# Regrouping the layer-1 hidden blocks over the two MLP PSUM banks of a hand-synchronised DLRM tower, with the semaphore counts that follow

A Trainium2 kernel in raw Bass, reviewed for correctness before it was run.

## The reference

~~~python
import numpy as np
import jax
import jax.numpy as jnp
def _softmax(x, axis=-1):
    return jax.nn.softmax(x, axis=axis)
def _gelu(x):
    return jax.nn.gelu(x, approximate=True)
def _silu(x):
    return jax.nn.silu(x)
def _sigmoid(x):
    return jax.nn.sigmoid(x)
def _layernorm(x, axis=-1, eps=1e-05):
    m = jnp.mean(x, axis=axis, keepdims=True)
    v = jnp.var(x, axis=axis, keepdims=True)
    return (x - m) / jnp.sqrt(v + eps)
def _scatter_add(tgt, idx, src, axis=0):
    return tgt.at[idx].add(src)
def _segment_sum(src, seg, n):
    return jax.ops.segment_sum(src, seg, n)
kernel_name = 'mk_dlrm_tower_d1_rec_r8_502266'
def setup_inputs(seed: int=0):
    np.random.seed(seed)
    _w = jnp.asarray
    def _rec_inputs():
        import jax
        import jax.numpy as jnp
        _tk = jax.random.key(seed)
        ids = jnp.stack([jax.random.randint(jax.random.fold_in(_tk, 200 + f), (512,), 0, v, jnp.int32) for f, v in enumerate([1000, 12500, 1250, 1000, 1000, 1000, 125000, 1000, 1250, 12500, 1250, 1000, 12500, 12500, 12500, 1000, 12500, 1000, 1000, 1000, 12500, 1000, 1250, 1250, 1250, 1250])], axis=1)
        tbl_0 = 0.05 * jax.random.normal(jax.random.fold_in(_tk, 500 + 0), (1000, 128), jnp.float32)
        tbl_1 = 0.05 * jax.random.normal(jax.random.fold_in(_tk, 500 + 1), (12500, 128), jnp.float32)
        tbl_2 = 0.05 * jax.random.normal(jax.random.fold_in(_tk, 500 + 2), (1250, 128), jnp.float32)
        tbl_3 = 0.05 * jax.random.normal(jax.random.fold_in(_tk, 500 + 3), (1000, 128), jnp.float32)
        tbl_4 = 0.05 * jax.random.normal(jax.random.fold_in(_tk, 500 + 4), (1000, 128), jnp.float32)
        tbl_5 = 0.05 * jax.random.normal(jax.random.fold_in(_tk, 500 + 5), (1000, 128), jnp.float32)
        tbl_6 = 0.05 * jax.random.normal(jax.random.fold_in(_tk, 500 + 6), (125000, 128), jnp.float32)
        tbl_7 = 0.05 * jax.random.normal(jax.random.fold_in(_tk, 500 + 7), (1000, 128), jnp.float32)
        tbl_8 = 0.05 * jax.random.normal(jax.random.fold_in(_tk, 500 + 8), (1250, 128), jnp.float32)
        tbl_9 = 0.05 * jax.random.normal(jax.random.fold_in(_tk, 500 + 9), (12500, 128), jnp.float32)
        tbl_10 = 0.05 * jax.random.normal(jax.random.fold_in(_tk, 500 + 10), (1250, 128), jnp.float32)
        tbl_11 = 0.05 * jax.random.normal(jax.random.fold_in(_tk, 500 + 11), (1000, 128), jnp.float32)
        tbl_12 = 0.05 * jax.random.normal(jax.random.fold_in(_tk, 500 + 12), (12500, 128), jnp.float32)
        tbl_13 = 0.05 * jax.random.normal(jax.random.fold_in(_tk, 500 + 13), (12500, 128), jnp.float32)
        tbl_14 = 0.05 * jax.random.normal(jax.random.fold_in(_tk, 500 + 14), (12500, 128), jnp.float32)
        tbl_15 = 0.05 * jax.random.normal(jax.random.fold_in(_tk, 500 + 15), (1000, 128), jnp.float32)
        tbl_16 = 0.05 * jax.random.normal(jax.random.fold_in(_tk, 500 + 16), (12500, 128), jnp.float32)
        tbl_17 = 0.05 * jax.random.normal(jax.random.fold_in(_tk, 500 + 17), (1000, 128), jnp.float32)
        tbl_18 = 0.05 * jax.random.normal(jax.random.fold_in(_tk, 500 + 18), (1000, 128), jnp.float32)
        tbl_19 = 0.05 * jax.random.normal(jax.random.fold_in(_tk, 500 + 19), (1000, 128), jnp.float32)
        tbl_20 = 0.05 * jax.random.normal(jax.random.fold_in(_tk, 500 + 20), (12500, 128), jnp.float32)
        tbl_21 = 0.05 * jax.random.normal(jax.random.fold_in(_tk, 500 + 21), (1000, 128), jnp.float32)
        tbl_22 = 0.05 * jax.random.normal(jax.random.fold_in(_tk, 500 + 22), (1250, 128), jnp.float32)
        tbl_23 = 0.05 * jax.random.normal(jax.random.fold_in(_tk, 500 + 23), (1250, 128), jnp.float32)
        tbl_24 = 0.05 * jax.random.normal(jax.random.fold_in(_tk, 500 + 24), (1250, 128), jnp.float32)
        tbl_25 = 0.05 * jax.random.normal(jax.random.fold_in(_tk, 500 + 25), (1250, 128), jnp.float32)
        _rk = jax.random.fold_in(_tk, 7)
        r_dense_features = -0.000520686 + 1.00062 * jax.random.normal(jax.random.fold_in(_rk, 101), (512, 128), jnp.float32)
        W_top1 = 0.0405887 * jax.random.normal(jax.random.fold_in(_tk, 801), (607, 512), jnp.float32)
        W_top2 = 0.0441942 * jax.random.normal(jax.random.fold_in(_tk, 802), (512, 256), jnp.float32)
        W_top3 = 0.0625 * jax.random.normal(jax.random.fold_in(_tk, 803), (256, 1), jnp.float32)
        b_top1 = jnp.zeros((512,), jnp.float32)
        b_top2 = jnp.zeros((256,), jnp.float32)
        return (r_dense_features, ids, tbl_0, tbl_1, tbl_2, tbl_3, tbl_4, tbl_5, tbl_6, tbl_7, tbl_8, tbl_9, tbl_10, tbl_11, tbl_12, tbl_13, tbl_14, tbl_15, tbl_16, tbl_17, tbl_18, tbl_19, tbl_20, tbl_21, tbl_22, tbl_23, tbl_24, tbl_25, W_top1, b_top1, W_top2, b_top2, W_top3)
    r_dense_features, ids, tbl_0, tbl_1, tbl_2, tbl_3, tbl_4, tbl_5, tbl_6, tbl_7, tbl_8, tbl_9, tbl_10, tbl_11, tbl_12, tbl_13, tbl_14, tbl_15, tbl_16, tbl_17, tbl_18, tbl_19, tbl_20, tbl_21, tbl_22, tbl_23, tbl_24, tbl_25, W_top1, b_top1, W_top2, b_top2, W_top3 = _rec_inputs()
    def _L0_rec_setup():
        import jax, jax.numpy as jnp
        import numpy as np
        B, F, D = (2048, 26, 128)
        key = jax.random.key(seed)
        k1, k2 = jax.random.split(key)
        dense_features = jax.random.normal(k1, (B, D), dtype=jnp.float32)
        sparse_values = jax.random.normal(k2, (B, F, D), dtype=jnp.float32)
        return {'dense_features': dense_features, 'sparse_values': sparse_values}
    _L0_rec_all = _L0_rec_setup()
    _L0_rec_in = {k: v for k, v in _L0_rec_all.items() if k in ()}
    del _L0_rec_all
    return {'r_dense_features': r_dense_features, 'ids': ids, 'tbl_0': tbl_0, 'tbl_1': tbl_1, 'tbl_2': tbl_2, 'tbl_3': tbl_3, 'tbl_4': tbl_4, 'tbl_5': tbl_5, 'tbl_6': tbl_6, 'tbl_7': tbl_7, 'tbl_8': tbl_8, 'tbl_9': tbl_9, 'tbl_10': tbl_10, 'tbl_11': tbl_11, 'tbl_12': tbl_12, 'tbl_13': tbl_13, 'tbl_14': tbl_14, 'tbl_15': tbl_15, 'tbl_16': tbl_16, 'tbl_17': tbl_17, 'tbl_18': tbl_18, 'tbl_19': tbl_19, 'tbl_20': tbl_20, 'tbl_21': tbl_21, 'tbl_22': tbl_22, 'tbl_23': tbl_23, 'tbl_24': tbl_24, 'tbl_25': tbl_25, 'W_top1': W_top1, 'b_top1': b_top1, 'W_top2': W_top2, 'b_top2': b_top2, 'W_top3': W_top3}
def reference(r_dense_features, ids, tbl_0, tbl_1, tbl_2, tbl_3, tbl_4, tbl_5, tbl_6, tbl_7, tbl_8, tbl_9, tbl_10, tbl_11, tbl_12, tbl_13, tbl_14, tbl_15, tbl_16, tbl_17, tbl_18, tbl_19, tbl_20, tbl_21, tbl_22, tbl_23, tbl_24, tbl_25, W_top1, b_top1, W_top2, b_top2, W_top3):
    import jax
    import jax.numpy as jnp
    def _L0_rec_ref(dense_features, sparse_values):
        import jax, jax.numpy as jnp
        import numpy as np
        B, F, D = (2048, 26, 128)
        sd = jnp.einsum('bfd,bd->bf', sparse_values, dense_features)
        ss = jnp.einsum('bfd,bgd->bfg', sparse_values, sparse_values)
        iu, ju = jnp.triu_indices(F, k=1)
        pairs = ss[:, iu, ju]
        return jnp.concatenate([dense_features, sd, pairs], axis=1)
    e = jnp.stack([tbl_0[ids[:, 0]], tbl_1[ids[:, 1]], tbl_2[ids[:, 2]], tbl_3[ids[:, 3]], tbl_4[ids[:, 4]], tbl_5[ids[:, 5]], tbl_6[ids[:, 6]], tbl_7[ids[:, 7]], tbl_8[ids[:, 8]], tbl_9[ids[:, 9]], tbl_10[ids[:, 10]], tbl_11[ids[:, 11]], tbl_12[ids[:, 12]], tbl_13[ids[:, 13]], tbl_14[ids[:, 14]], tbl_15[ids[:, 15]], tbl_16[ids[:, 16]], tbl_17[ids[:, 17]], tbl_18[ids[:, 18]], tbl_19[ids[:, 19]], tbl_20[ids[:, 20]], tbl_21[ids[:, 21]], tbl_22[ids[:, 22]], tbl_23[ids[:, 23]], tbl_24[ids[:, 24]], tbl_25[ids[:, 25]]], axis=1)
    z = _L0_rec_ref(r_dense_features, e)
    z = z.reshape(z.shape[0], -1)
    h = jnp.concatenate([z, r_dense_features], axis=1)
    h = jnp.maximum(h @ W_top1 + b_top1, 0.0)
    h = jnp.maximum(h @ W_top2 + b_top2, 0.0)
    y = h @ W_top3
    return y
_drawn_inputs = setup_inputs
def setup_inputs(seed=0):
    import zlib
    import numpy as np
    out = dict(_drawn_inputs(seed))
    spreads = {'b_top1': (0.0, 0.1), 'b_top2': (0.0, 0.1)}
    factors = {}
    for name, (base, spread) in spreads.items():
        noise = np.random.default_rng([zlib.crc32(name.encode()), seed]).standard_normal(out[name].shape)
        drawn = base * np.exp(spread * noise) if base else spread * noise
        out[name] = jnp.asarray(drawn.astype(out[name].dtype))
    for name, factor in factors.items():
        out[name] = (out[name] * factor).astype(out[name].dtype)
    return out
~~~

## The kernel before

This version failed with a data race:

~~~text
PsumBankConflict: PSUM bank conflict (core 0): Activation READ(mlp0) and the earlier PE WRITE(mlp0) both use PSUM bank 6, partitions 0-31, and nothing orders them: the earlier instruction is PE instruction #302 and engine Activation is only synchronized with PE instructions through #294. Two engines may not access one 2048-byte PSUM bank within the same 32-partition quadrant at the same time, reads included and whether or not their bytes overlap (here partitions 0-127 on PE and 0-127 on Activation): the bank is one single-ported RAM per partition and the hardware does not arbitrate. On trn2 the NEFF runs to completion and NRT reports TRAINIUM_NC_ERROR_TYPE_PSUM_COLLISION (NRT_EXEC_COMPLETED_WITH_ERR, code 1004), a colliding read can return corrupted data and a colliding Activation or DVE write is mostly dropped; measured for every pairing of a PE write, an Activation read or write and a DVE read or write in one block, clean across quadrants and across banks. Order the two with a semaphore wait, or put them on different banks. (neuron-cc's scheduler fences such pairs, in a pass concourse does not run; Tile serializes the accesses to each PSUM bank.)
Prior Instruction I-1385 :  PE Matmult out=[dt.float32@mlp0_set+128:[[512, 128], [1, 128]]] in=[dt.float32@pairs_set+768:[[1792, 128], [1, 128]], dt.float32@wp_set+4352:[[4608, 128], [1, 128]]] start_tensor_calc=False stop_tensor_calc=True tile_size=(128, 128) tile_position=(0, 0)  update:S[layer1_done]++1
[cut]
~~~

~~~python
from contextlib import ExitStack
import concourse.bass as bass
from concourse import mybir
BATCH = 512
FEATURES = 26
DIM = 128
TILE = 128
TILES = BATCH // TILE
HIDDEN1 = 512
HIDDEN2 = 256
SLOT_PITCH = 32
ONEHOT_TABLES = [0, 3, 4, 5, 7, 11, 15]
ONEHOT_ROWS = 1000
ACT_CHUNKS = 1
SLOTS = FEATURES + 1
GATHERED_TABLES = [f for f in range(FEATURES) if f not in ONEHOT_TABLES]
N_ONEHOT = len(ONEHOT_TABLES)
N_GATHERED = len(GATHERED_TABLES)
DENSE_SLOT = N_ONEHOT
FIRST_GATHERED_SLOT = N_ONEHOT + 1
SLOT_FEATURE = ONEHOT_TABLES + [FEATURES] + GATHERED_TABLES
COLUMNS = SLOTS - 1
PAIR_CHUNKS = -(-COLUMNS // 4)
FOLDED_CHUNKS = [2, 4, 5, 6]
FOLDED_WEIGHTS = {2: PAIR_CHUNKS, 4: 4, 5: 5, 6: PAIR_CHUNKS + 1}
WEIGHT_CHUNKS = PAIR_CHUNKS + 2
def place_of(f, k):
    if k < 8:
        return 64 + 16 * (k % 4) + 2 * f + k // 4, PAIR_CHUNKS - 1
    if k < 16:
        return 32 * (k % 4) + 2 * f + k // 4 - 2, 2
    return 32 * (k % 4) + f, k // 4
def dlrm_tower(nc, gather_ids, onehot_ids, onehot_biases, tables, dense_t, w_pairs, w_dense_a, w_dense_b,
               b1, w2, b2, w3, identity, out):
    F32, I32 = mybir.dt.float32, mybir.dt.int32
    F16, F32R = mybir.dt.float16, mybir.dt.float32r
    ALU, ACT = mybir.AluOpType, mybir.ActivationFunctionType
    ROW_CHUNKS = -(-ONEHOT_ROWS // 128)
    DVE_CHUNKS = ROW_CHUNKS - ACT_CHUNKS
    LAST_ROWS = ONEHOT_ROWS - 128 * (ROW_CHUNKS - 1)
    UPPER_BITS = -(1 << 12)
    BATCH_T = 4
    BATCHES = -(-N_GATHERED // BATCH_T)
    BATCH_SIZE = [min(BATCH_T, N_GATHERED - BATCH_T * b) for b in range(BATCHES)]
    GROUP = 4
    DOT_ROWS = (GROUP - 1) * SLOT_PITCH + COLUMNS
    PHASE = 8
    PHASES = TILE // GROUP // PHASE
    FOLDED_TILES = TILES - 1
    WARMING = 64
    CHUNKS1 = HIDDEN1 // 128
    CHUNKS2 = HIDDEN2 // 128
    ctx = ExitStack()
    with ctx:
        def sb(name, shape, dt=F32):
            return ctx.enter_context(nc.sbuf_tensor(name, shape, dt))
        def pb(name, shape):
            return ctx.enter_context(nc.psum_tensor(name, shape, F32))
        def sem(name):
            return ctx.enter_context(nc.semaphore(name))
        gather_idx = sb("gather_idx", [128, TILES, N_GATHERED], I32)
        rows = sb("rows", [128, 2, N_GATHERED, DIM])
        embT = sb("embT", [128, BATCH, SLOT_PITCH])
        pairs = sb("pairs", [128, 2, PAIR_CHUNKS, TILE])
        ident = sb("ident", [128, 128])
        ids_i = sb("ids_i", [128, 2, BATCH], I32)
        ids_h = sb("ids_h", [128, 2, BATCH], F16)
        bias = sb("bias", [128, 2 + ACT_CHUNKS])
        distance = sb("distance", [128, BATCH], F16)
        zeros = sb("zeros", [128, 128], F16)
        table = sb("table", [128, 2, ROW_CHUNKS, DIM])
        masked = sb("masked", [128, 2, ROW_CHUNKS, DIM], I32)
        high = sb("high", [128, 2, ROW_CHUNKS, DIM], F32R)
        low = sb("low", [128, 2, ROW_CHUNKS, DIM], F32R)
        onehot = sb("onehot", [128, 2, ROW_CHUNKS, BATCH], F32R)
        denseT = sb("denseT", [128, BATCH])
        wp = sb("wp", [128, WEIGHT_CHUNKS, HIDDEN1])
        wda = sb("wda", [128, HIDDEN1])
        wdb = sb("wdb", [128, HIDDEN1])
        w2s = sb("w2s", [128, CHUNKS1, HIDDEN2])
        w3s = sb("w3s", [128, CHUNKS2])
        b1s = sb("b1s", [128, CHUNKS1])
        b2s = sb("b2s", [128, CHUNKS2])
        h1 = sb("h1", [128, CHUNKS1, TILE])
        h2 = sb("h2", [128, CHUNKS2, TILE])
        y = sb("y", [1, BATCH])
        turned = [pb(f"turned{i}", [128, BATCH_T, TILE]) for i in range(2)]
        dots = [pb(f"dots{i}", [128, PHASE, 128]) for i in range(2)]
        mlp = [pb(f"mlp{i}", [128, 512]) for i in range(2)]
        selected = [dots[i][:, 0:4, :].rearrange("p a b -> p (a b)") for i in range(2)]
        spread = nc.dram_tensor("spread", (FOLDED_TILES, 2, 128, 2 * TILE), F32, kind="Internal").ap()
        gather_ids_loaded = sem("gather_ids_loaded")
        ident_loaded = sem("ident_loaded")
        bias_loaded = sem("bias_loaded")
        onehot_ids_loaded = [sem(f"onehot_ids_loaded{i}") for i in range(2)]
        table_loaded = [sem(f"table_loaded{i}") for i in range(2)]
        mlp_loaded = sem("mlp_loaded")
        dense_loaded = sem("dense_loaded")
        gathered = [[sem(f"gathered{i}_{b}") for b in range(BATCHES)] for i in range(2)]
        zeros_ready = sem("zeros_ready")
        pad_zeroed = sem("pad_zeroed")
        ids_relative = sem("ids_relative")
        high_ready = sem("high_ready")
        masked_ready = sem("masked_ready")
        low_ready = sem("low_ready")
        onehot_ready = [sem("onehot_ready_act"), sem("onehot_ready_dve")]
        distance_ready = sem("distance_ready")
        table_selected = sem("table_selected")
        table_placed = sem("table_placed")
        slots_ready = sem("slots_ready")
        weights_added = sem("weights_added")
        transposed = sem("transposed")
        batch_placed = [sem("batch_placed_act"), sem("batch_placed_dve")]
        pairs_zeroed = sem("pairs_zeroed")
        dots_done = sem("dots_done")
        dots_copied = [sem("dots_copied_act"), sem("dots_copied_dve")]
        spread_written = sem("spread_written")
        folded = [sem(f"folded{i}") for i in range(2)]
        layer1_done = sem("layer1_done")
        h1_ready = [sem("h1_ready_act"), sem("h1_ready_dve")]
        layer2_done = sem("layer2_done")
        h2_ready = [sem("h2_ready_act"), sem("h2_ready_dve")]
        layer3_done = sem("layer3_done")
        y_ready = sem("y_ready")
        stored = sem("stored")
        PROLOGUE = []
        for i in range(max(N_ONEHOT, BATCHES)):
            if i < N_ONEHOT:
                PROLOGUE.append(("table", 0, i))
            if i < BATCHES:
                PROLOGUE.append(("batch", 0, i))
        def steps(text):
            names = {"D": "dots", "B": "batch", "P": "layer1_dense", "L": "layer1", "M": "layer2", "Y": "layer3"}
            return [(names[w[0]], *map(int, w[1:].split("."))) for w in text.split()]
        STEPS = PROLOGUE + steps("""
            B1.0 B1.1 D0.0 D0.1 D0.2 D0.3 B1.2 B1.3 B1.4 P0.0
            D1.0 D1.1 B2.0 D1.2 D1.3 B2.1 L0.0 M0.0 B2.2 Y0.0 B2.3 B2.4 P1.0
            D2.0 D2.1 B3.0 D2.2 D2.3 L1.0 M1.0 B3.1 Y1.0 B3.2 P2.0 L2.0 B3.3 M2.0 B3.4 Y2.0
            D3.0 D3.1 D3.2 D3.3 P3.0 L3.0 M3.0 Y3.0""")
        def dots_no(t, i):
            return t * PHASES + i
        def batch_no(t, b):
            return t * BATCHES + b
        def batch_placer(n):
            return 0 if n < BATCHES else n % 2
        def placed_by(engine, n):
            return sum(batch_placer(b) == engine for b in range(n))
        MLP_LOADS = [(wda[:, :], w_dense_a), (wdb[:, :], w_dense_b), (b1s[:, :], b1), (b2s[:, :], b2),
                     (w3s[:, :], w3), (w2s[:, :, :], w2)]
        MLP_LOADS += [(wp[:, c, :], w_pairs[:, c, :]) for c in range(WEIGHT_CHUNKS)]
        MLP_LOADED = 16 * len(MLP_LOADS)
        FOLDS = 2
        block = ctx.enter_context(nc.Block())
        @block.sync
        def _(sp):
            sp.dma_start(gather_idx[:, :, :], gather_ids).then_inc(gather_ids_loaded, 16)
            full = 128 * (ROW_CHUNKS - 1)
            for i in range(N_ONEHOT):
                if i >= 2:
                    sp.wait_ge(ids_relative, i - 1)
                sp.dma_start(ids_i[:, i % 2, :], onehot_ids[i:i + 1, :].broadcast_to([128, BATCH])
                             ).then_inc(onehot_ids_loaded[i % 2], 16)
                if i == 0:
                    sp.dma_start(bias[:, :], onehot_biases).then_inc(bias_loaded, 16)
                if i >= 2:
                    sp.wait_ge(low_ready, i - 1)
                sp.dma_start(table[:, i % 2, 0:ROW_CHUNKS - 1, :],
                             tables[ONEHOT_TABLES[i]][0:full, :].rearrange("(c p) d -> p c d", p=128)
                             ).then_inc(table_loaded[i % 2], 16)
                if i == 0:
                    sp.wait_ge(pad_zeroed, 1)
                sp.dma_start(table[0:LAST_ROWS, i % 2, ROW_CHUNKS - 1, :],
                             tables[ONEHOT_TABLES[i]][full:ONEHOT_ROWS, :]).then_inc(table_loaded[i % 2], 16)
                if i == 0:
                    sp.dma_start(ident[:, :], identity).then_inc(ident_loaded, 16)
                if i == 1:
                    sp.dma_start(denseT[:, :], dense_t).then_inc(dense_loaded, 16)
            for dst, src in MLP_LOADS:
                sp.dma_start(dst, src).then_inc(mlp_loaded, 16)
            for t in range(FOLDED_TILES):
                for engine in range(2):
                    sp.wait_ge(dots_copied[engine], dots_no(t + 1, 0))
                sp.dma_start(spread[t].rearrange("h p x -> p h x"),
                             pairs[:, t % 2, 0:4, :].rearrange("p (h c) s -> p h (c s)", h=2)
                             ).then_inc(spread_written, 16)
                sp.wait_ge(spread_written, 16 * (t + 1))
                sp.dma_start(pairs[64:128, t % 2, PAIR_CHUNKS - 1, :],
                             spread[t, 0].rearrange("(r i) (c s) -> r (i c) s", r=4, c=2)[:, 0:16, :]
                             ).then_inc(folded[t % 2], 16)
                sp.dma_start(pairs[:, t % 2, 2, :],
                             spread[t, 1].rearrange("(r i) (c s) -> r (i c) s", r=4, c=2)[:, 0:32, :]
                             ).then_inc(folded[t % 2], 16)
            sp.wait_ge(y_ready, TILES)
            sp.dma_start(out, y[0:1, :]).then_inc(stored, 16)
            sp.wait_ge(stored, 16)
        @block.gpsimd
        def _(pool):
            nc.gpsimd.memset(embT[:, :, SLOTS:SLOT_PITCH], 0.0).then_inc(slots_ready, 1)
            pool.wait_ge(gather_ids_loaded, 16)
            for t in range(TILES):
                for n in range(N_GATHERED):
                    b = n // BATCH_T
                    if t >= 2 and n % BATCH_T == 0:
                        pool.wait_ge(transposed, batch_no(t - 2, b) + 1)
                    pool.indirect_dma_start(
                        out=rows[:, t % 2, n, :], out_offset=None, in_=tables[GATHERED_TABLES[n]][:, :],
                        in_offset=bass.IndirectOffsetOnAxis(ap=gather_idx[:, t, n:n + 1], axis=0),
                    ).then_inc(gathered[t % 2][b], 16)
        def hidden(m):
            return mlp[m % 2][:, (m // 2) * TILE:(m // 2 + 1) * TILE]
        def place_batch(eng, copy, engine, t, b):
            eng.wait_ge(transposed, batch_no(t, b) + 1)
            n, s = BATCH_SIZE[b], FIRST_GATHERED_SLOT + BATCH_T * b
            bank = turned[batch_no(t, b) % 2]
            copy(embT[:, t * TILE:(t + 1) * TILE, s:s + n].rearrange("p b s -> p s b"),
                 bank[:, 0:n, :]).then_inc(batch_placed[engine], 1)
        def copy_dots(eng, copy, engine, t, i):
            n = dots_no(t, i)
            eng.wait_ge(dots_done, n + 1)
            if n == 0:
                eng.wait_ge(pairs_zeroed, 1)
            if t >= 2 and i == 0:
                eng.wait_ge(layer1_done, CHUNKS1 * (t - 1))
            for j in (2 * engine, 2 * engine + 1):
                height = 32 if j < GROUP - 1 else COLUMNS
                block_of_j = dots[n % 2][32 * j:32 * j + height, :, COLUMNS * j:COLUMNS * (j + 1)]
                for r in range(4):
                    chunks = -(-(COLUMNS - r) // 4)
                    s0 = i * PHASE * GROUP + j
                    last = copy(
                        pairs[32 * r:32 * r + height, t % 2, 0:chunks, s0:s0 + (PHASE - 1) * GROUP + 1:GROUP]
                        .rearrange("p c g -> p g c"),
                        block_of_j[:, :, r::4])
            last.then_inc(dots_copied[engine], 1)
        @block.scalar
        def _(act):
            def copy(dst, src):
                return nc.scalar.copy(dst, src)
            def relate_ids(i):
                act.wait_ge(onehot_ids_loaded[i % 2], 16 * (i // 2 + 1))
                if i >= 2:
                    act.wait_ge(onehot_ready[1], DVE_CHUNKS * (i - 1))
                nc.scalar.activation(ids_h[:, i % 2, :], ids_i[:, i % 2, :], ACT.Identity,
                                     bias=bias[:, 0:1]).then_inc(ids_relative, 1)
            def make_onehot(i):
                act.wait_ge(ids_relative, i + 1)
                if i >= 2:
                    act.wait_ge(table_selected, i - 1)
                for n in range(ACT_CHUNKS):
                    m = i * ACT_CHUNKS + n
                    if m >= 1:
                        act.wait_ge(onehot_ready[0], m)
                    nc.scalar.activation(distance[:, :], ids_h[:, i % 2, :], ACT.Abs,
                                         bias=bias[:, 2 + n:3 + n]).then_inc(distance_ready, 1)
                    act.wait_ge(distance_ready, m + 1)
                    nc.scalar.activation(onehot[:, i % 2, DVE_CHUNKS + n, :], distance[:, :], ACT.Relu,
                                         bias=bias[:, 1:2], scale=-1.0).then_inc(onehot_ready[0], 1)
            def split_high(i):
                act.wait_ge(masked_ready, i + 1)
                if i >= 2:
                    act.wait_ge(table_selected, i - 1)
                nc.scalar.copy(high[:, i % 2, :, :], masked[:, i % 2, :, :].bitcast(F32)).then_inc(high_ready, 1)
            def step(kind, t, i):
                if kind == "table":
                    act.wait_ge(table_selected, i + 1)
                    nc.scalar.copy(embT[:, :, i], selected[i % 2][:, :]).then_inc(table_placed, 1)
                elif kind == "batch" and batch_placer(batch_no(t, i)) == 0:
                    place_batch(act, copy, 0, t, i)
                elif kind == "dots":
                    copy_dots(act, copy, 0, t, i)
                elif kind == "layer1":
                    if t == 0:
                        act.wait_ge(mlp_loaded, MLP_LOADED)
                    for m in (0, 2):
                        act.wait_ge(layer1_done, CHUNKS1 * t + m + 1)
                        nc.scalar.activation(h1[:, m, :], hidden(m), ACT.Relu,
                                             bias=b1s[:, m:m + 1]).then_inc(h1_ready[0], 1)
                elif kind == "layer2":
                    act.wait_ge(layer2_done, CHUNKS2 * t + 1)
                    nc.scalar.activation(h2[:, 0, :], mlp[0][:, 0:TILE], ACT.Relu,
                                         bias=b2s[:, 0:1]).then_inc(h2_ready[0], 1)
            act.wait_ge(bias_loaded, 16)
            relate_ids(0)
            done = 0
            for i in range(N_ONEHOT):
                split_high(i)
                make_onehot(i)
                if i + 1 < N_ONEHOT:
                    relate_ids(i + 1)
                if i:
                    step(*PROLOGUE[done])
                    step(*PROLOGUE[done + 1])
                    done += 2
            for s in STEPS[done:]:
                step(*s)
        @block.vector
        def _(dve):
            def copy(dst, src):
                return nc.vector.tensor_copy(dst, src)
            def make_onehot(i):
                if i >= 2:
                    dve.wait_ge(table_selected, i - 1)
                dve.wait_ge(ids_relative, i + 1)
                for c in range(DVE_CHUNKS):
                    nc.vector.tensor_scalar(onehot[:, i % 2, c, :], ids_h[:, i % 2, :], float(128 * c),
                                            None, ALU.is_equal).then_inc(onehot_ready[1], 1)
            def mask_table(i):
                dve.wait_ge(table_loaded[i % 2], 32 * (i // 2 + 1))
                if i >= 2:
                    dve.wait_ge(high_ready, i - 1)
                nc.vector.tensor_scalar(masked[:, i % 2, :, :], table[:, i % 2, :, :].bitcast(I32), UPPER_BITS,
                                        None, ALU.bitwise_and).then_inc(masked_ready, 1)
            def split_low(i):
                dve.wait_ge(masked_ready, i + 1)
                if i >= 2:
                    dve.wait_ge(table_selected, i - 1)
                nc.vector.tensor_tensor(low[:, i % 2, :, :], table[:, i % 2, :, :],
                                        masked[:, i % 2, :, :].bitcast(F32), ALU.subtract).then_inc(low_ready, 1)
            def step(kind, t, i):
                if kind == "batch" and batch_placer(batch_no(t, i)) == 1:
                    place_batch(dve, copy, 1, t, i)
                elif kind == "dots":
                    copy_dots(dve, copy, 1, t, i)
                elif kind == "layer1":
                    if t == 0:
                        dve.wait_ge(mlp_loaded, MLP_LOADED)
                    for m in (1, 3):
                        dve.wait_ge(layer1_done, CHUNKS1 * t + m + 1)
                        nc.vector.tensor_scalar(h1[:, m, :], hidden(m), b1s[:, m:m + 1], 0.0,
                                                ALU.add, ALU.max).then_inc(h1_ready[1], 1)
                elif kind == "layer2":
                    dve.wait_ge(layer2_done, CHUNKS2 * (t + 1))
                    nc.vector.tensor_scalar(h2[:, 1, :], mlp[1][:, 0:TILE], b2s[:, 1:2], 0.0,
                                            ALU.add, ALU.max).then_inc(h2_ready[1], 1)
                elif kind == "layer3":
                    dve.wait_ge(layer3_done, t + 1)
                    nc.vector.tensor_copy(y[0:1, t * TILE:(t + 1) * TILE], mlp[0][0:1, 256:256 + TILE]
                                          ).then_inc(y_ready, 1)
            nc.vector.memset(zeros[:, :], 0.0).then_inc(zeros_ready, 1)
            nc.vector.memset(table[:, :, ROW_CHUNKS - 1, :], 0.0).then_inc(pad_zeroed, 1)
            nc.vector.memset(pairs[:, :, :, :], 0.0).then_inc(pairs_zeroed, 1)
            for i in range(N_ONEHOT):
                mask_table(i)
                split_low(i)
                make_onehot(i)
            dve.wait_ge(dense_loaded, 16)
            nc.vector.tensor_copy(embT[:, :, DENSE_SLOT], denseT[:, :]).then_inc(slots_ready, 1)
            dve.wait_ge(mlp_loaded, MLP_LOADED)
            nc.vector.tensor_tensor(wda[:, :], wda[:, :], wdb[:, :], ALU.add).then_inc(weights_added, 1)
            for s in STEPS:
                step(*s)
        @block.tensor
        def _(pe):
            def cols(m):
                return slice(128 * m, 128 * (m + 1))
            def step(kind, t, i):
                if kind == "table":
                    if i >= 2:
                        pe.wait_ge(table_placed, i - 1)
                    for c in range(ROW_CHUNKS):
                        if c < DVE_CHUNKS:
                            pe.wait_ge(onehot_ready[1], i * DVE_CHUNKS + c + 1)
                        else:
                            pe.wait_ge(onehot_ready[0], i * ACT_CHUNKS + c - DVE_CHUNKS + 1)
                        for part, ready in ((high, high_ready), (low, low_ready)):
                            if c == 0:
                                pe.wait_ge(ready, i + 1)
                            last = nc.tensor.matmul(selected[i % 2][:, :], part[:, i % 2, c, :], onehot[:, i % 2, c, :],
                                                    start=(part is high and c == 0),
                                                    stop=(part is low and c == ROW_CHUNKS - 1))
                    last.then_inc(table_selected, 1)
                elif kind == "batch":
                    n = batch_no(t, i)
                    if n == 0:
                        pe.wait_ge(ident_loaded, 16)
                    pe.wait_ge(gathered[t % 2][i], 16 * BATCH_SIZE[i] * (t // 2 + 1))
                    if n >= 2:
                        placer = batch_placer(n - 2)
                        pe.wait_ge(batch_placed[placer], placed_by(placer, n - 1))
                    for m in range(BATCH_SIZE[i]):
                        last = nc.tensor.transpose(turned[n % 2][:, m, :], rows[:, t % 2, BATCH_T * i + m, :],
                                                   ident[:, :])
                    last.then_inc(transposed, 1)
                elif kind == "dots":
                    n = dots_no(t, i)
                    if i == 0:
                        for engine in range(2):
                            pe.wait_ge(batch_placed[engine], placed_by(engine, batch_no(t + 1, 0)))
                    if n == 0:
                        pe.wait_ge(table_placed, N_ONEHOT)
                        pe.wait_ge(slots_ready, 2)
                    if n >= 2:
                        for engine in range(2):
                            pe.wait_ge(dots_copied[engine], n - 1)
                    for g in range(PHASE):
                        s = t * TILE + (i * PHASE + g) * GROUP
                        last = nc.tensor.matmul(dots[n % 2][0:DOT_ROWS, g, 0:GROUP * COLUMNS],
                                                embT[:, s:s + GROUP, :].rearrange("p s k -> p (s k)")[:, 0:DOT_ROWS],
                                                embT[:, s:s + GROUP, 1:SLOTS], start=True, stop=True)
                    last.then_inc(dots_done, 1)
                elif kind == "layer1_dense":
                    if t == 0:
                        pe.wait_ge(mlp_loaded, MLP_LOADED)
                        pe.wait_ge(weights_added, 1)
                    if t >= 1:
                        pe.wait_ge(y_ready, t)
                    for m in range(CHUNKS1):
                        nc.tensor.matmul(hidden(m), wda[:, cols(m)], denseT[:, t * TILE:(t + 1) * TILE],
                                         start=(m < 2), stop=False, skip_group_check=True)
                elif kind == "layer1":
                    for engine in range(2):
                        pe.wait_ge(dots_copied[engine], dots_no(t + 1, 0))
                    if t < FOLDED_TILES:
                        pe.wait_ge(folded[t % 2], (t // 2 + 1) * FOLDS * 16)
                        chunks = [(FOLDED_WEIGHTS[c], c) for c in FOLDED_CHUNKS]
                    else:
                        chunks = [(c, c) for c in range(PAIR_CHUNKS)]
                    for m in range(CHUNKS1):
                        for w, c in chunks:
                            last = nc.tensor.matmul(hidden(m), wp[:, w, cols(m)], pairs[:, t % 2, c, :],
                                                    start=False, stop=(c == PAIR_CHUNKS - 1), skip_group_check=True)
                        last.then_inc(layer1_done, 1)
                elif kind == "layer2":
                    pe.wait_ge(h1_ready[0], 2 * t + 2)
                    for m in range(CHUNKS2):
                        for c in range(CHUNKS1):
                            if m == 0 and c % 2 == 1:
                                pe.wait_ge(h1_ready[1], 2 * t + 1 + c // 2)
                            last = nc.tensor.matmul(mlp[m][:, 0:TILE], w2s[:, c, 128 * m:128 * (m + 1)],
                                                    h1[:, c, :], start=(c == 0), stop=(c == CHUNKS1 - 1))
                        last.then_inc(layer2_done, 1)
                elif kind == "layer3":
                    for c in range(CHUNKS2):
                        pe.wait_ge(h2_ready[c], t + 1)
                        last = nc.tensor.matmul(mlp[0][0:1, 256:256 + TILE], w3s[:, c:c + 1], h2[:, c, :],
                                                start=(c == 0), stop=(c == CHUNKS2 - 1))
                    last.then_inc(layer3_done, 1)
            pe.wait_ge(zeros_ready, 1)
            for _ in range(WARMING):
                nc.tensor.matmul(mlp[0][:, 0:128], zeros[:, :], zeros[:, :], start=True, stop=True)
            for s in STEPS:
                step(*s)
def pair_row(a, b):
    a, b = min(a, b), max(a, b)
    if b == FEATURES:
        return DIM + a
    return DIM + FEATURES + a * (2 * FEATURES - a - 1) // 2 + b - a - 1
def kernel(**inputs):
    import numpy as np
    import concourse.bacc as bacc
    from concourse.bass_utils import run_bass_kernel_spmd
    ids = np.asarray(inputs["ids"])
    w1 = np.asarray(inputs["W_top1"])
    place = np.full((128, WEIGHT_CHUNKS), w1.shape[0])
    for k in range(COLUMNS):
        for f in range(k + 1):
            row = pair_row(SLOT_FEATURE[f], SLOT_FEATURE[k + 1])
            place[32 * (k % 4) + f, k // 4] = row
            partition, chunk = place_of(f, k)
            place[partition, FOLDED_WEIGHTS[chunk]] = row
    padded = np.concatenate([w1, np.zeros((1, HIDDEN1), w1.dtype)])
    arrays = {
        "gather_ids": ids[:, GATHERED_TABLES].reshape(TILES, TILE, N_GATHERED).transpose(1, 0, 2),
        "onehot_ids": ids[:, ONEHOT_TABLES].T,
        "onehot_biases": np.stack([-np.arange(128), np.ones(128)] + [
            np.full(128, -128 * (-(-ONEHOT_ROWS // 128) - ACT_CHUNKS + n)) for n in range(ACT_CHUNKS)
        ], axis=1).astype(np.float32),
        "dense_t": np.asarray(inputs["r_dense_features"]).T,
        "w_pairs": padded[place],
        "w_dense_a": w1[0:DIM],
        "w_dense_b": w1[w1.shape[0] - DIM:],
        "b1": np.asarray(inputs["b_top1"]).reshape(-1, 128).T,
        "w2": np.asarray(inputs["W_top2"]).reshape(-1, 128, HIDDEN2).transpose(1, 0, 2),
        "b2": np.asarray(inputs["b_top2"]).reshape(-1, 128).T,
        "w3": np.asarray(inputs["W_top3"]).reshape(-1, 128).T,
        "identity": np.eye(128, dtype=np.float32),
    }
    arrays |= {f"tbl_{f}": np.asarray(inputs[f"tbl_{f}"]) for f in range(FEATURES)}
    arrays = {n: np.ascontiguousarray(a) for n, a in arrays.items()}
    nc = bacc.Bacc("TRN2", target_bir_lowering=False, num_devices=1)
    aps = {n: nc.dram_tensor(n, a.shape, mybir.dt.from_np(a.dtype), kind="ExternalInput").ap()
           for n, a in arrays.items()}
    out = nc.dram_tensor("out", (1, BATCH), mybir.dt.float32, kind="ExternalOutput").ap()
    dlrm_tower(nc, aps["gather_ids"], aps["onehot_ids"], aps["onehot_biases"],
               [aps[f"tbl_{f}"] for f in range(FEATURES)], aps["dense_t"], aps["w_pairs"], aps["w_dense_a"],
               aps["w_dense_b"], aps["b1"], aps["w2"], aps["b2"], aps["w3"], aps["identity"], out)
    r = run_bass_kernel_spmd(nc, [arrays], core_ids=[0])
    return r.results[0]["out"].reshape(BATCH, 1)
~~~

## The change

The kernel gathers or one-hot-selects embeddings, forms pairwise dots per sample, and runs a three-layer MLP over four 128-sample tiles, with semaphores placed by hand. This version gives each evacuating engine its own PSUM bank for layer 1. Hidden blocks 0 to 2 go to `mlp[0]` and are drained by the Scalar engine, while block 3 goes to `mlp[1]` and is drained by the Vector engine. `layer1_done` now counts finished banks instead of finished blocks, so a reader starts only when its whole bank is complete while the tensor engine goes on in the other bank. The layer-3 output moves to the last quarter of `mlp[0]`.

~~~diff
--- before.py
+++ after.py
@@ -49,8 +49,9 @@
     FOLDED_TILES = TILES - 1
     WARMING = 64
     CHUNKS1 = HIDDEN1 // 128
     CHUNKS2 = HIDDEN2 // 128
+    BANK_BLOCKS = CHUNKS1 - 1
     ctx = ExitStack()
     with ctx:
         def sb(name, shape, dt=F32):
             return ctx.enter_context(nc.sbuf_tensor(name, shape, dt))
@@ -206,9 +207,9 @@
                         out=rows[:, t % 2, n, :], out_offset=None, in_=tables[GATHERED_TABLES[n]][:, :],
                         in_offset=bass.IndirectOffsetOnAxis(ap=gather_idx[:, t, n:n + 1], axis=0),
                     ).then_inc(gathered[t % 2][b], 16)
         def hidden(m):
-            return mlp[m % 2][:, (m // 2) * TILE:(m // 2 + 1) * TILE]
+            return mlp[m // BANK_BLOCKS][:, (m % BANK_BLOCKS) * TILE:(m % BANK_BLOCKS + 1) * TILE]
         def place_batch(eng, copy, engine, t, b):
             eng.wait_ge(transposed, batch_no(t, b) + 1)
             n, s = BATCH_SIZE[b], FIRST_GATHERED_SLOT + BATCH_T * b
             bank = turned[batch_no(t, b) % 2]
@@ -219,9 +220,9 @@
             eng.wait_ge(dots_done, n + 1)
             if n == 0:
                 eng.wait_ge(pairs_zeroed, 1)
             if t >= 2 and i == 0:
-                eng.wait_ge(layer1_done, CHUNKS1 * (t - 1))
+                eng.wait_ge(layer1_done, 2 * (t - 1))
             for j in (2 * engine, 2 * engine + 1):
                 height = 32 if j < GROUP - 1 else COLUMNS
                 block_of_j = dots[n % 2][32 * j:32 * j + height, :, COLUMNS * j:COLUMNS * (j + 1)]
                 for r in range(4):
@@ -270,12 +271,12 @@
                     copy_dots(act, copy, 0, t, i)
                 elif kind == "layer1":
                     if t == 0:
                         act.wait_ge(mlp_loaded, MLP_LOADED)
-                    for m in (0, 2):
-                        act.wait_ge(layer1_done, CHUNKS1 * t + m + 1)
-                        nc.scalar.activation(h1[:, m, :], hidden(m), ACT.Relu,
-                                             bias=b1s[:, m:m + 1]).then_inc(h1_ready[0], 1)
+                    act.wait_ge(layer1_done, 2 * t + 1)
+                    for m in range(BANK_BLOCKS):
+                        last = nc.scalar.activation(h1[:, m, :], hidden(m), ACT.Relu, bias=b1s[:, m:m + 1])
+                    last.then_inc(h1_ready[0], 1)
                 elif kind == "layer2":
                     act.wait_ge(layer2_done, CHUNKS2 * t + 1)
                     nc.scalar.activation(h2[:, 0, :], mlp[0][:, 0:TILE], ACT.Relu,
                                          bias=b2s[:, 0:1]).then_inc(h2_ready[0], 1)
@@ -323,19 +324,20 @@
                     copy_dots(dve, copy, 1, t, i)
                 elif kind == "layer1":
                     if t == 0:
                         dve.wait_ge(mlp_loaded, MLP_LOADED)
-                    for m in (1, 3):
-                        dve.wait_ge(layer1_done, CHUNKS1 * t + m + 1)
-                        nc.vector.tensor_scalar(h1[:, m, :], hidden(m), b1s[:, m:m + 1], 0.0,
-                                                ALU.add, ALU.max).then_inc(h1_ready[1], 1)
+                    dve.wait_ge(layer1_done, 2 * (t + 1))
+                    for m in range(BANK_BLOCKS, CHUNKS1):
+                        last = nc.vector.tensor_scalar(h1[:, m, :], hidden(m), b1s[:, m:m + 1], 0.0,
+                                                       ALU.add, ALU.max)
+                    last.then_inc(h1_ready[1], 1)
                 elif kind == "layer2":
                     dve.wait_ge(layer2_done, CHUNKS2 * (t + 1))
                     nc.vector.tensor_scalar(h2[:, 1, :], mlp[1][:, 0:TILE], b2s[:, 1:2], 0.0,
                                             ALU.add, ALU.max).then_inc(h2_ready[1], 1)
                 elif kind == "layer3":
                     dve.wait_ge(layer3_done, t + 1)
-                    nc.vector.tensor_copy(y[0:1, t * TILE:(t + 1) * TILE], mlp[0][0:1, 256:256 + TILE]
+                    nc.vector.tensor_copy(y[0:1, t * TILE:(t + 1) * TILE], mlp[0][0:1, 3 * TILE:4 * TILE]
                                           ).then_inc(y_ready, 1)
             nc.vector.memset(zeros[:, :], 0.0).then_inc(zeros_ready, 1)
             nc.vector.memset(table[:, :, ROW_CHUNKS - 1, :], 0.0).then_inc(pad_zeroed, 1)
             nc.vector.memset(pairs[:, :, :, :], 0.0).then_inc(pairs_zeroed, 1)
@@ -405,9 +407,9 @@
                     if t >= 1:
                         pe.wait_ge(y_ready, t)
                     for m in range(CHUNKS1):
                         nc.tensor.matmul(hidden(m), wda[:, cols(m)], denseT[:, t * TILE:(t + 1) * TILE],
-                                         start=(m < 2), stop=False, skip_group_check=True)
+                                         start=(m % BANK_BLOCKS == 0), stop=False, skip_group_check=True)
                 elif kind == "layer1":
                     for engine in range(2):
                         pe.wait_ge(dots_copied[engine], dots_no(t + 1, 0))
                     if t < FOLDED_TILES:
@@ -418,22 +420,23 @@
                     for m in range(CHUNKS1):
                         for w, c in chunks:
                             last = nc.tensor.matmul(hidden(m), wp[:, w, cols(m)], pairs[:, t % 2, c, :],
                                                     start=False, stop=(c == PAIR_CHUNKS - 1), skip_group_check=True)
-                        last.then_inc(layer1_done, 1)
+                        if m >= BANK_BLOCKS - 1:
+                            last.then_inc(layer1_done, 1)
                 elif kind == "layer2":
-                    pe.wait_ge(h1_ready[0], 2 * t + 2)
+                    pe.wait_ge(h1_ready[0], t + 1)
                     for m in range(CHUNKS2):
                         for c in range(CHUNKS1):
-                            if m == 0 and c % 2 == 1:
-                                pe.wait_ge(h1_ready[1], 2 * t + 1 + c // 2)
+                            if m == 0 and c == BANK_BLOCKS:
+                                pe.wait_ge(h1_ready[1], t + 1)
                             last = nc.tensor.matmul(mlp[m][:, 0:TILE], w2s[:, c, 128 * m:128 * (m + 1)],
                                                     h1[:, c, :], start=(c == 0), stop=(c == CHUNKS1 - 1))
                         last.then_inc(layer2_done, 1)
                 elif kind == "layer3":
                     for c in range(CHUNKS2):
                         pe.wait_ge(h2_ready[c], t + 1)
-                        last = nc.tensor.matmul(mlp[0][0:1, 256:256 + TILE], w3s[:, c:c + 1], h2[:, c, :],
+                        last = nc.tensor.matmul(mlp[0][0:1, 3 * TILE:4 * TILE], w3s[:, c:c + 1], h2[:, c, :],
                                                 start=(c == 0), stop=(c == CHUNKS2 - 1))
                     last.then_inc(layer3_done, 1)
             pe.wait_ge(zeros_ready, 1)
             for _ in range(WARMING):
~~~

## The check

The check is the build for the chip, then a run in the instruction-level simulator with its race detector on. The run must end, and the outputs must be finite and agree with the reference within bounds. The ways it can end:

A. it passes
B. a data race: two accesses to the same memory (SBUF, PSUM or DRAM) that nothing orders, a PSUM bank conflict among them
C. a semaphore race: a wait that different increments can meet, or an increment or clear that is not ordered with a wait and can change what the wait sees
D. deadlock or hang: instructions wait on each other for ever, whether the build finds the cycle, the simulator stops, or the run times out
E. NaN or inf turns up in an output or on the way
F. wrong values: finite, but they differ from the reference by more than the check allows
G. a read of memory that was never written or still holds another tile's data, or an access out of bounds
H. the build refuses the kernel: no space, an operand or instruction that the hardware rules do not allow, or a check of the builder such as low-precision accumulation
I. the chip stops the program with an error

## The review, before the run

**Bank ownership in layer 1 (highest risk).** With `BANK_BLOCKS = 3`, `hidden(0..2)` is `mlp[0]` columns 0–383 and `hidden(3)` is `mlp[1]` columns 0–127.
- PE increments under `if m >= BANK_BLOCKS - 1`, so at m=2 and m=3, which is two per tile.
- ACT waits for `2 * t + 1`. At that count every PE write to `mlp[0]` in this tile is complete, and PE's remaining layer-1 writes go to `mlp[1]`.
- DVE waits for `2 * (t + 1)` and reads only `mlp[1]`.
- The old conflict, ACT reading block 0 while PE wrote block 2 of the same bank, is closed.

**Layer 2 over the same banks.**
- m=0 overwrites `mlp[0]` after `pe.wait_ge(h1_ready[0], t + 1)`. That increment sits on the last of ACT's three activations, and `copy_dots` already relies on one increment covering earlier work of an in-order engine.
- m=1 overwrites `mlp[1]` after `h1_ready[1] >= t + 1`, taken at m=0, c=3, before `h1[:, 3]` is read.
- Of PE's writes to the `mlp` banks, ACT's layer-2 read of `mlp[0]` at `layer2_done >= 2t+1` overlaps only those to `mlp[1]`.

**Layer 3 and the next tile.**
- PE writes `mlp[0][0:1, 384:512]` after `h2_ready[0]`, so ACT has left that bank. c=1 waits for `h2_ready[1]`, so DVE has left `mlp[1]`.
- DVE reads y after `layer3_done`.
- `layer1_dense` of the next tile waits for `y_ready >= t` before rewriting either bank.

**Written bits.**
- The Trainium skill's "PSUM — Partial Sum Buffer" says a start matmul clears the bits of the whole 2 KiB bank over the written quadrants.
- `start=(m % BANK_BLOCKS == 0)` is true for m=0 and m=3, the first matmul in each bank. Blocks 1 and 2 therefore overwrite first and accumulate later.
- No other start lands in these banks between `P` and `L` of one tile; the `D` and `B` steps there use `dots` and `turned`.
- `stop` falls on c=6, the last chunk in both chunk lists.

**Reuse of `pairs`.**
- `copy_dots` waits for `2 * (t - 1)`: 2 at t=2 (L0 complete) and 4 at t=3 (L1 complete). A stale factor of `CHUNKS1` here would have hung; it was changed.
- The fold DMAs into the same half finished earlier, because L waits for `folded` at 32, 32 and 64 for t=0, 1, 2.
- `folded[0]` cannot mix rounds. The t=2 spread needs D2 copies, which need L0, which needed 32.

**`h1`, `h2`, `y`.** ACT rewrites `h1` at L(t+1) only after PE's L(t+1), which follows M(t) on PE. `h2` is ordered the same way through Y(t) and `layer2_done`. `y` columns are disjoint.

**Deadlock.**
- All three compute engines follow one `STEPS` order, and each wait looks back to earlier work or to PE's part of the same step.
- P1 needs Y0 on DVE, and Y0 stands before it.
- SP needs `dots_copied` of 4, 8 and 12, all of which arrive before the matching L step.

**PSUM space.** `turned` takes 2 banks, `dots` 4 and `mlp` 2, so all 8 are used and none is shared by accident. ACT and DVE read `dots` in different quadrants (0–63 against 64–121).

**Folded layout and stale data.**
- `place_of` agrees with the rearrange: partition 64+16r+2f+c in chunk 6, and 32r+2f+c in chunk 2.
- Stale folded values left in chunk 6 rows 64–127 for tile 3 meet zero weights and are finite. So do rows 26–31 of the j=3 columns.

**Numerics.** Everything is fp32 except the one-hot selection, where tables are split into high and low parts. The ids are below 1000 and exact in fp16.

**Least trusted place.** The start flags of blocks 1 and 2, which carry no clear of their own and depend on the bank-wide clear by block 0. The earlier layout relied on the same rule for its second block, but that run stopped before any value was compared. Tiles 1 to 3 had not reached their MLP steps either.

A 88%, B 4%, C 1%, D 2%, E 1%, F 2%, G 1%, H 1%, I 0%.

Forecast: A.

## The result

The version passed the check.

## Why

**What failed before.** The tool names PE instruction #302 and says Activation was synchronized only through #294.

Counting PE instructions in `STEPS` order up to the first layer-1 step:
- 64 warming matmuls
- 112 for the seven tables
- 19 transposes for tile 0 and 19 for tile 1
- 32 for D0
- 4 for P0.0
- 16 for D1.0 and D1.1
- 4 for B2.0
- 16 for D1.2 and D1.3
- 4 for B2.1

That makes 290. L0.0 then issues four matmuls per block, so #294 ends block 0 and #302 ends block 2. The operand offsets agree: `mlp0_set+128` was block 2 in the old layout. ACT was reading block 0 of a bank in which PE was still writing block 2.

**What orders it now.** Blocks 0 to 2 are `mlp[0]` and block 3 is `mlp[1]`. The line `if m >= BANK_BLOCKS - 1:` gives two increments per tile, after blocks 2 and 3. ACT waits for `2 * t + 1` (1, 3, 5, 7), when `mlp[0]` is finished. DVE waits for `2 * (t + 1)` (2, 4, 6, 8) and takes its layer-1 block from `mlp[1]`. An increment left after block 0 would have let ACT back into a bank that PE was writing.

**Handing the banks back.** Layer 2 writes `mlp[0]` after `pe.wait_ge(h1_ready[0], t + 1)`, and that increment sits on ACT's last activation. PE waits for `h1_ready[1]` at `c == BANK_BLOCKS` during m=0, before any m=1 write to `mlp[1]`. Layer 3 waits for both `h2_ready` semaphores. The next tile's dense step waits for `y_ready`. A leftover `2 * t + 2` on `h1_ready[0]` would ask for 2 in tile 0, where ACT now gives 1, and PE would stop.

**Written bits.** `start=(m % BANK_BLOCKS == 0)` fires on blocks 0 and 3, the first layer-1 write in each bank. Blocks 1 and 2 rely on the bank-wide clear made by block 0. Had `m < 2` stayed, block 1 would have cleared block 0's bits, so block 0's dense sum would be overwritten. Block 3 would have had no clear.

**The distant count.** `copy_dots` now waits for `2 * (t - 1)`. With the old factor, ACT and DVE would wait at D2.0 for 4, which needs L1.0. On PE, L1.0 stands after D2.2, and D2.2 waits for the D2.0 copies.

**Not settled.** The slips above were not run. The earlier run shows only the tile-0 conflict, and all parts of the change were tested together. Moving layer 3's output to `3 * TILE` seems not to be needed for order: at column 256 the `h1_ready`, `h2_ready` and `y_ready` waits would also cover it. That too was not run.

## On a chip

Nothing shown is a run on a chip, so speed is open, including whether three blocks on ACT against one on DVE is a good split. The PSUM skill page gives the bank-wide clear and the bank-and-quadrant collision rule as measured on trn2, which supports the layout. How closely the simulator's arithmetic, the float32r selection included, matches the chip is not shown.

## The review in hindsight

The forecast was right. The deciding step was to follow bank ownership and counts together: "PE increments under `if m >= BANK_BLOCKS - 1`, so at m=2 and m=3, which is two per tile", then both readers' waits, then the start flags per bank.

It also followed the changed count to its distant user in `copy_dots`, where a stale factor would have stopped the kernel. It named the start flags as the least trusted place and said rightly that the earlier run had compared no values.

Its line "Tiles 1 to 3 had not reached their MLP steps either" was stated without support. The count places the reported conflict in tile 0's layer 1, and PE could not pass the `h1_ready[0]` wait of layer 2 before ACT's read, so the line holds if the run stopped at that report. It did not ask whether the layer-3 move was needed for order, which makes no difference to the verdict.

## What to carry to other kernels

When PSUM blocks over the same partitions, written by one engine and drained by others, are regrouped, give each reader a bank that the writer has finished, and make its wait need the increment after the last write to that bank, not just one after an earlier block. Then recheck, besides the waits that let the writer back into each bank, two things: which matmul is first in each bank, since its start flag clears written bits for the whole bank on the quadrants it writes, and every wait on a semaphore whose increments per trip changed, including waits in code that looks unrelated. When a race report gives instruction numbers, count them out in program order to see which step and tile the conflict lies in.
